# A change to a kernel

A Trainium2 kernel in raw Bass for eight cores. Each change is traced through the code before it is run; then its result is given, and at the end why.

## The inputs

From the reference program:

~~~python
kernel_name = 'mk_recurrent_d1_jaxref_2048_a84446'
def setup_inputs(seed: int = 0):
    np.random.seed(seed)
    _w = jnp.asarray
    def _L0_attn_setup():
        import math
        import jax, jax.numpy as jnp
        import numpy as np
        HID = 2048
        H = 16
        HKV = 8
        D = HID // H
        F = D
        SEQ = 2048
        BATCH = 2
        THETA = 10000.0
        def _rotate_half(x):
            x1, x2 = (x[..., :x.shape[-1] // 2], x[..., x.shape[-1] // 2:])
            return jnp.concatenate((-x2, x1), axis=-1)
        def _softmax_kernel(x, R):
            n = jnp.sqrt(jnp.sum(x * x, axis=-1, keepdims=True))
            x = x / jnp.maximum(n, 1e-06)
            p = jnp.einsum('...d,ed->...e', x, R)
            feats = jnp.concatenate([jnp.sin(p), jnp.cos(p)], axis=-1)
            return feats / math.sqrt(F)
        key = jax.random.key(seed)
        ks = jax.random.split(key, 10)
        s = lambda k, shape, scale=0.02: jax.random.normal(k, shape, dtype=jnp.float32) * scale
        return {'hidden_states': jax.random.normal(ks[0], (BATCH, SEQ, HID), dtype=jnp.float32), 'Wq': s(ks[1], (HID, HID)), 'bq': s(ks[2], (HID,)), 'Wk': s(ks[3], (HKV * D, HID)), 'bk': s(ks[4], (HKV * D,)), 'Wv': s(ks[5], (HKV * D, HID)), 'bv': s(ks[6], (HKV * D,)), 'Wo': s(ks[7], (HID, HID)), 'bo': s(ks[8], (HID,)), 'rand_matrix': jax.random.normal(ks[9], (F // 2, D), dtype=jnp.float32)}
    _L0_attn_in = _L0_attn_setup()
    def _L0_ffn_setup():
        import jax, jax.numpy as jnp
        import numpy as np
        K_TOP = 2
        key = jax.random.key(seed)
        ks = jax.random.split(key, 6)
        s = 0.02
        B, S, H, D = (4, 1024, 2048, 1024)
        E_SH, E_RT = (2, 16)
        return {'x': jax.random.normal(ks[0], (B, S, H), dtype=jnp.float32), 'Wsh_up': jax.random.normal(ks[1], (E_SH, H, D), dtype=jnp.float32) * s, 'Wsh_down': jax.random.normal(ks[2], (E_SH, D, H), dtype=jnp.float32) * s, 'Wrt_up': jax.random.normal(ks[3], (E_RT, H, D), dtype=jnp.float32) * s, 'Wrt_down': jax.random.normal(ks[4], (E_RT, D, H), dtype=jnp.float32) * s, 'W_router': jax.random.normal(ks[5], (H, E_RT), dtype=jnp.float32) * s}
    _L0_ffn_in = _L0_ffn_setup()
    _d = {
        "L0_attn_hidden_states": _L0_attn_in["hidden_states"],
        "L0_attn_Wq": _L0_attn_in["Wq"],
        "L0_attn_bq": _L0_attn_in["bq"],
        "L0_attn_Wk": _L0_attn_in["Wk"],
        "L0_attn_bk": _L0_attn_in["bk"],
        "L0_attn_Wv": _L0_attn_in["Wv"],
        "L0_attn_bv": _L0_attn_in["bv"],
        "L0_attn_Wo": _L0_attn_in["Wo"],
        "L0_attn_bo": _L0_attn_in["bo"],
        "L0_attn_rand_matrix": _L0_attn_in["rand_matrix"],
        "L0_ffn_Wsh_up": _L0_ffn_in["Wsh_up"],
        "L0_ffn_Wsh_down": _L0_ffn_in["Wsh_down"],
        "L0_ffn_Wrt_up": _L0_ffn_in["Wrt_up"],
        "L0_ffn_Wrt_down": _L0_ffn_in["Wrt_down"],
        "L0_ffn_W_router": _L0_ffn_in["W_router"],
    }
    _x0 = _d["L0_attn_hidden_states"]
    _d["L0_attn_hidden_states"] = jax.random.normal(jax.random.fold_in(jax.random.key(seed), 1), (2, 8192, 2048), dtype=_x0.dtype)
    del _x0
    return _d
~~~

## The kernel

This version passes the check below. Parts that the changes do not touch are left out, as marked.

~~~python
import math
from contextlib import ExitStack
import numpy as np
import ml_dtypes
import concourse.bass as bass
import concourse.mybir as mybir
from concourse.bass_utils import run_bass_kernel_spmd
F32 = mybir.dt.float32
I32 = mybir.dt.int32
BF16 = mybir.dt.bfloat16
AF = mybir.ActivationFunctionType
ALU = mybir.AluOpType
AX = mybir.AxisListType
NCORE = 8
HID = 2048
KCN = 16
H = 16
HKV = 8
NHEADS = H + HKV
DFF = 1024
DCN = 8
MCN = 16
NRT = 16
NSH = 2
NE = NSH + NRT
NBLK = 48
HALF = NBLK // 2
PER = 3
FAR = 65536.0
TWO_PI_IN = 6.283184
INV_2PI = 1.0 / 6.283185307179586
MAGIC = 12582912.0
MASKV = 2.0 / 128.0
def build_program(TC=2048):
    NG = TC // 128
    NT = 2 * NG
    ST = 512
    NST = TC // ST
    STG = ST // 16
    SGC = ST // 16
    NOC = H + HKV + HKV
    nc = bass.Bass("TRN2", target_bir_lowering=False)
    def din(n, s, d=F32):
        return nc.dram_tensor(n, s, d, kind="ExternalInput").ap()
    def scratch(n, s, d=BF16):
        return nc.dram_tensor(n, s, d, kind="Internal").ap()
    x_d = din("x", [TC, HID])
    xs_d = din("xs", [TC, HID])
# ... lines 49 to 57 left out
    bv_d = din("bv", [128, 8])
    bo_d = din("bo", [1, HID])
    cos_d = din("cosf", [128, TC])
    sin_d = din("sinf", [128, TC])
    mask_d = din("maskc", [128, 256], BF16)
    id_d = din("identc", [128, 128], BF16)
    pm_d = din("pmat", [128, 128], BF16)
    tri_d = din("tri", [128, 128], BF16)
    num_d = din("num", [128, 66])
    tok_d = din("tok", [128, 512], I32)
    offr_d = din("offr", [128, 1])
    offs_d = din("offs", [128, 1])
    out_d = nc.dram_tensor("out", [TC, HID], F32, kind="ExternalOutput").ap()
    xT_dram = scratch("xT_scr", [NT, 128, HID])
    xtm_dram = scratch("xtm_scr", [TC, HID])
    satt_dram = scratch("satt_scr", [H, NST, 128, ST])
    slot_dram = scratch("slot_scr", [NBLK * 128, 16], I32)
    ysh_dram = scratch("ysh_scr", [TC, HID], F32)
    y_dram = scratch("y_scr", [2 * TC, HID], F32)
    ctx = ExitStack()
    def sbuf(n, s, d, c=ctx):
        return c.enter_context(nc.sbuf_tensor(n, s, d))
    rt_sb = sbuf("rt_sb", [128, 128], BF16)
    wr_sb = sbuf("wr_sb", [128, 256], BF16)
    mask_sb = sbuf("mask_sb", [128, 256], BF16)
# ... lines 83 to 94 left out
    p1 = sbuf("p1", [128, 16], F32)
    p2 = sbuf("p2", [128, 16], F32)
# ... lines 97 to 147 left out
    after = sbuf("after", [128, 16], F32, c2)
# ... lines 149 to 153 left out
    slot[0] = sbuf("slot0", [128, 32768], BF16)
    c4 = ExitStack()
    slot[1] = sbuf("slot1", [128, 32768], BF16, c4)
    c3 = ExitStack()
    xT_sh = [sbuf(f"xT_sh{i}", [128, 8192], BF16, c3) for i in range(2)]
    hT_sh = sbuf("hT_sh", [128, 2 * 8 * 512], BF16, c3)
    y_sh = [sbuf(f"y_sh{i}", [128, HID], F32, c3) for i in range(2)]
    c3.close()
    xg = [sbuf(f"xg{i}", [128, HID], BF16, c4) for i in range(3)]
    xgT = [sbuf(f"xgT{i}", [128, HID], BF16, c4) for i in range(2)]
    hb = [sbuf(f"hb{i}", [128, DFF], BF16, c4) for i in range(2)]
    hT = [sbuf(f"hT{i}", [128, DFF], BF16, c4) for i in range(2)]
    y_b = [sbuf(f"y_b{i}", [128, HID], F32, c4) for i in range(2)]
    c4.close()
    bo_sb = sbuf("bo_sb", [128, HID], F32)
    y1_b = [sbuf(f"y1_b{i}", [128, HID], F32) for i in range(2)]
    y2_b = [sbuf(f"y2_b{i}", [128, HID], F32) for i in range(2)]
    ys_b = [sbuf(f"ys_b{i}", [128, HID], F32) for i in range(2)]
    xr_b = [sbuf(f"xr_b{i}", [128, HID], F32) for i in range(2)]
    at_b = [sbuf(f"at_b{i}", [128, HID], BF16) for i in range(2)]
    at_c = [sbuf(f"at_c{i}", [128, HID], BF16) for i in range(2)]
    sg_b = sbuf("sg_b", [128, HID], F32)
    s_b = sbuf("s_b", [128, HID], F32)
    o_b = [sbuf(f"o_b{i}", [128, HID], F32) for i in range(2)]
    pb = [ctx.enter_context(nc.psum_tensor(f"pb{i}", [128, 512], F32))
          for i in range(8)]
    pbh = [p.bitcast(BF16) for p in pb]
    def sem(n):
        return ctx.enter_context(nc.semaphore(n))
    d_const_sp, d_const_pool, s_set = sem("d_const_sp"), sem("d_const_pool"), sem("s_set")
    d_x = [sem(f"d_x{i}") for i in range(3)]
    d_xT = [sem(f"d_xT{i}") for i in range(2)]
    d_tm = [sem(f"d_tm{i}") for i in range(2)]
# ... lines 187 to 202 left out
    d_xsh = [sem(f"d_xsh{i}") for i in range(2)]
    p_shu, p_shd, a_shg, v_she, a_she = (sem("p_shu"), sem("p_shd"), sem("a_shg"),
                                         sem("v_she"), sem("a_she"))
    d_ysh = [sem(f"d_ysh{i}") for i in range(2)]
    d_xg = [sem(f"d_xg{i}") for i in range(3)]
    p_xT, v_xT, p_used, a_gelu = sem("p_xT"), sem("v_xT"), sem("p_used"), sem("a_gelu")
    p_hT, v_hT, v_y, a_y = sem("p_hT"), sem("v_hT"), sem("v_y"), sem("a_y")
    d_y = [sem(f"d_y{i}") for i in range(2)]
    d_wo = [sem(f"d_wo{i}") for i in range(4)]
    d_bo = sem("d_bo")
    d_y1 = [sem(f"d_y1{i}") for i in range(2)]
    d_y2 = [sem(f"d_y2{i}") for i in range(2)]
    d_ys = [sem(f"d_ys{i}") for i in range(2)]
    d_xr = [sem(f"d_xr{i}") for i in range(2)]
    d_at = [sem(f"d_at{i}") for i in range(2)]
    a_at = sem("a_at")
    p_wo, v_z, a_silu, v_s, v_o, d_out = (sem("p_wo"), sem("v_z"), sem("a_silu"),
                                          sem("v_s"), sem("v_o"), sem("d_out"))
    blk = ctx.enter_context(nc.Block())
    qkv_w = ([(wq_d, i) for i in range(16)] + [(wk_d, i) for i in range(8)]
             + [(wv_d, i) for i in range(8)])
    USE = 8
    def head_of(tensors, st, k):
        t = (tensors[0] if k < H else tensors[1])[st % 2]
        b = (k if k < H else k - H) * ST
        return t[:, b:b + ST]
    GH = 4
    NGH = NHEADS // GH
    def qkv_of(gi, i):
        if gi == NGH:
            return [NGH * 5 + i // 2] if i % 2 else []
        return [gi * 5 + i] + ([gi * 5 + 4] if i == GH - 1 else [])
    def slot_of(b):
        return 0 if b == 0 else 1 if b == NBLK - 1 else 1 - b % 2
    def nth_of(b):
        return (b + 1) // 2 if slot_of(b) == 0 else b // 2 - 1 + b % 2
    def before(b):
        return 0 if b == 1 else NBLK - 2 if b == NBLK - 1 else b - 2
    def list_at(b):
        return nth_of(b) + HALF * slot_of(b)
    def over_e(t):
        return bass.AP(t, 0, [[16, 128], [1, 16], [0, 16]])
    def over_g(t, w=16):
        return bass.AP(t, 0, [[w, 128], [0, 16], [1, 16]])
    def by_e(t):
        return bass.AP(t, 0, [[256, 128], [16, 16], [1, 16]])
    @blk.sync
    def sp_program(y):
        for dst, src in [(mask_sb, mask_d), (id_sb, id_d), (pm_sb, pm_d), (tri_sb, tri_d),
                         (num_sb, num_d), (tok_sb, tok_d),
                         (bq_sb, bq_d), (bk_sb, bk_d), (bv_sb, bv_d),
                         (offr_sb, offr_d), (offs_sb, offs_d)]:
            y.dma_start(out=dst[:], in_=src).then_inc(d_const_sp, 16)
        def ln_store(G):
            if G < NG:
                y.wait_ge(a_nrm, G + 1)
                y.dma_start(out=xtm_dram[G * 128:(G + 1) * 128, :],
                            in_=xn_tm[G % 2][:]).then_inc(d_tm[G % 2], 16)
            y.wait_ge(v_ev, G + 1)
            y.wait_ge(a_ev, G + 1)
            y.dma_start(out=xT_dram[G], in_=xT_st[G % 2][:]).then_inc(d_xT[G % 2], 16)
        for G in range(NT):
            src = xs_d if G < NG else x_d
            g = G % NG
            if G >= 3:
# ... lines 268 to 271 left out
            if G >= 2:
                ln_store(G - 2)
        ln_store(NT - 2)
        ln_store(NT - 1)
        y.wait_ge(s_set, 4)
        y.dma_start(out=bass.AP(slot_dram.tensor, 0, [[NBLK * 16, 128], [1, NBLK * 16]]),
                    in_=zero_sb[:]).then_inc(d_zero, 16)
        def att_store(st):
            y.wait_ge(a_av, (st + 1) * STG)
            dst = bass.AP(satt_dram.tensor, st * 128 * ST,
                          [[ST, 128], [NST * 128 * ST, H], [1, ST]])
            y.dma_start(out=dst, in_=attn_st[:]).then_inc(d_att, 16)
        y.wait_ge(d_xT[0], 16 * NG)
        y.wait_ge(d_xT[1], 16 * NG)
        for st in range(NST):
            if st >= 1:
                y.wait_ge(p_qkv, st * NOC)
            ap = bass.AP(xT_dram.tensor, (NG + st * 4) * 128 * HID,
                         [[HID, 128], [128 * HID, 4], [1, HID]])
            y.dma_start(out=xn_st[:], in_=ap).then_inc(d_xn_in, 16)
            if st >= 1:
                att_store(st - 1)
        att_store(NST - 1)
        y.wait_ge(d_slot, 16 * 32)
        y.dma_start(out=pair_i[:], in_=bass.AP(slot_dram.tensor, 0,
                                              [[16, 128], [128 * 16, NBLK], [1, 1]]),
                    allow_slow_non_contiguous=True).then_inc(d_tokix, 16)
        y.wait_ge(d_att, 16 * NST)
        y.wait_ge(p_av, NST * STG)
        def xsh_load(st):
            if st >= 2:
                y.wait_ge(p_shu, (st - 1) * 16)
            ap = bass.AP(xT_dram.tensor, st * 4 * 128 * HID,
                         [[HID, 128], [128 * HID, 4], [1, HID]])
            y.dma_start(out=xT_sh[st % 2][:], in_=ap).then_inc(d_xsh[st % 2], 16)
        xsh_load(0)
        xsh_load(1)
        for T in range(NG):
            if T % 4 == 0 and 2 <= T // 4 + 1 < NST:
                xsh_load(T // 4 + 1)
            y.wait_ge(v_she, (T + 1) * 2)
            y.wait_ge(a_she, (T + 1) * 2)
            y.dma_start(out=ysh_dram[T * 128:(T + 1) * 128, :],
                        in_=y_sh[T % 2][:]).then_inc(d_ysh[T % 2], 16)
        y.wait_ge(d_y[0], 16 * HALF)
        y.wait_ge(d_y[1], 16 * HALF)
        y.dma_start(out=bo_sb[:], in_=bass.AP(bo_d.tensor, 0, [[0, 128], [1, HID]])
                    ).then_inc(d_bo, 16)
        y.wait_ge(d_ysh[0], 16 * NG // 2)
        y.wait_ge(d_ysh[1], 16 * NG // 2)
        for h in range(H):
            rows = slice(h * 128, (h + 1) * 128)
            if h >= 2:
                y.wait_ge(v_z, 2 * (h - 1))
                y.wait_ge(v_o, 2 * (h - 1))
                y.wait_ge(a_at, h - 1)
            y.dma_start(out=ys_b[h % 2][:], in_=ysh_dram[rows, :]).then_inc(d_ys[h % 2], 16)
            y.dma_start(out=y1_b[h % 2][:], in_=y_dram[rows, :]).then_inc(d_y1[h % 2], 16)
            y.dma_start(out=y2_b[h % 2][:],
                        in_=y_dram[TC + h * 128:TC + (h + 1) * 128, :]).then_inc(d_y2[h % 2], 16)
            y.dma_start(out=xr_b[h % 2][:], in_=xs_d[rows, :]).then_inc(d_xr[h % 2], 16)
            ap = bass.AP(satt_dram.tensor, h * NST * 128 * ST,
                         [[ST, 128], [128 * ST, NST], [1, ST]])
            y.dma_start(out=at_b[h % 2][:], in_=ap).then_inc(d_at[h % 2], 16)
            if h >= 1:
                y.wait_ge(v_o, 2 * h)
                y.dma_start(out=out_d[(h - 1) * 128:h * 128, :],
                            in_=o_b[(h - 1) % 2][:]).then_inc(d_out, 16)
        y.wait_ge(v_o, 2 * H)
        y.dma_start(out=out_d[(H - 1) * 128:H * 128, :],
                    in_=o_b[(H - 1) % 2][:]).then_inc(d_out, 16)
        y.wait_ge(d_out, 16 * H)
    @blk.gpsimd
    def pool_program(g):
        for dst, src in [(wr_sb[:], wr_d), (rt_sb[:, 0:64], rt_d), (rt_sb[:, 64:128], rt_d),
                         (cos_sb[:], cos_d), (sin_sb[:], sin_d)]:
            g.dma_start(out=dst, in_=src).then_inc(d_const_pool, 16)
        g.memset(zero_sb[:], int(FAR)).then_inc(s_set, 1)
        last_row = g.to_reg(NE * 8 * 128 - 1)
        last_token = g.to_reg(TC - 1)
        last_pair = g.to_reg(2 * TC - 1)
        g.wait_ge(d_const_pool, 80)
        def w_load(st, j):
            J = st * NOC + j
            if j >= 3:
                g.wait_ge(p_qkv, J - 2)
            elif st >= 1:
                g.wait_ge(p_qkv, st * NOC)
            wt, oc = qkv_w[j]
            g.dma_start(out=wbuf[j % 3][:], in_=wt[oc]).then_inc(d_w[j % 3], 16)
        def rope_cos(st, k):
            n = st * NHEADS + k
            src = head_of((q_f, k_f), st, k)
            g.wait_ge(a_qkv, st * NOC + k + 1)
            if n >= 8:
                g.wait_ge(p_phi, n - 7)
            g.tensor_mul(sq_b[k % 8][:], src, src).then_inc(g_sq, 1)
            g.tensor_mul(qr_b[k % 8][:], src,
                         cos_sb[:, st * ST:(st + 1) * ST]).then_inc(g_cos, 1)
        for j in range(NOC):
            w_load(0, j)
        for st in range(NST):
# ... lines 374 to 407 left out
        def gather(b):
            if b >= 3:
                g.wait_ge(p_xT, 2 * (b - 2))
            q = list_at(b)
            g.indirect_dma_start(
                out=xg[b % 3][:], out_offset=None, in_=xtm_dram,
                in_offset=bass.IndirectOffsetOnAxis(ap=tokix[:, q:q + 1], axis=0),
                bounds_check=last_token, oob_is_err=False
            ).then_inc(d_xg[b % 3], 16)
        def y_store(b):
            g.wait_ge(v_y, (b + 1) * 2)
            g.wait_ge(a_y, (b + 1) * 2)
            q = list_at(b)
            g.indirect_dma_start(
                out=y_dram, in_=y_b[b % 2][:], in_offset=None,
                out_offset=bass.IndirectOffsetOnAxis(ap=pair_i[:, q:q + 1], axis=0),
                bounds_check=last_pair, oob_is_err=False
            ).then_inc(d_y[b % 2], 16)
        def ex_load(b, c):
            q = list_at(b)
            e = slot_of(b)
            if nth_of(b) >= 1:
                g.wait_ge(p_used, before(b) * USE + c + 1)
            elif c < 4:
                g.wait_ge(p_shu, ((NST - 1) * 2 + e) * 8 + 8)
            else:
                g.wait_ge(p_shd, (NG - 1) * 4 + c - 3)
            g.indirect_dma_start(
                out=slot[e][:, c * 4096:(c + 1) * 4096], out_offset=None,
# ... lines 437 to 455 left out
        for b in [1] + list(range(3, NBLK)):
            if b >= 3:
                y_store(b - 3)
            if b == NBLK - 1:
                gather(b)
                for c in range(4):
                    g.wait_ge(p_used, (NBLK - 3) * USE + 2 * c + 2)
                    g.dma_start(out=slot[0][:, c * 8192:(c + 1) * 8192],
                                in_=wo_d[c]).then_inc(d_wo[c], 16)
# ... lines 465 to 472 left out
    def pe_program(t):
        t.wait_ge(d_const_sp, 16 * 11)
        def logits(G):
            t.wait_ge(v_ev, G + 1)
            t.wait_ge(a_ev, G + 1)
            if G == 0:
                t.wait_ge(d_const_pool, 80)
            if G >= 2:
                t.wait_ge(v_lg, G - 1)
            for kc in range(KCN):
                mm = t.matmul(pb[4 + G % 2][:, 0:16], xT_st[G % 2][:, kc * 128:(kc + 1) * 128],
                              wr_sb[:, kc * 16:(kc + 1) * 16],
                              start=(kc == 0), stop=(kc == KCN - 1))
            mm.then_inc(p_lg, 1)
# ... lines 487 to 505 left out
        def qkv_mm(st, j):
            J = st * NOC + j
# ... lines 508 to 532 left out
        def norm_mm(st, k):
            n = st * NHEADS + k
            t.wait_ge(g_sq, n + 1)
            if k >= 2:
                t.wait_ge(a_ln, n - 1)
            elif st >= 1:
                t.wait_ge(v_vt, st * STG)
            t.matmul(pb[2 + k % 2][:, 0:ST], ones128[:], sq_b[k % 8][:],
                     start=True, stop=True).then_inc(p_nsq, 1)
        def rot_mm(st, k):
            n = st * NHEADS + k
            t.wait_ge(a_qkv, st * NOC + k + 1)
            if k >= 2:
                t.wait_ge(v_rsin, n - 1)
            elif st >= 1:
                t.wait_ge(v_mask, st * STG)
            t.matmul(pb[4 + k % 2][:, 0:ST], pm_sb[:], head_of((q_f, k_f), st, k),
                     start=True, stop=True).then_inc(p_pq, 1)
        for j in range(NOC):
            qkv_mm(0, j)
        for st in range(NST):
# ... lines 554 to 568 left out
            def av_mm(gg):
                m = st * STG + gg
                t.wait_ge(v_mask, m + 1)
                t.wait_ge(v_vt, m + 1)
                if gg >= 2:
                    t.wait_ge(a_av, m - 1)
                t.matmul(pb[6 + gg % 2][:, 0:256], v16_b[gg % 2][:], am_b[gg % 2][:],
                         start=True, stop=True).then_inc(p_av, 1)
# ... lines 577 to 594 left out
        def xpose(b):
            t.wait_ge(d_xg[b % 3], 16 * (b // 3 + 1))
            for hf in range(2):
                if b >= 1:
                    t.wait_ge(v_xT, 2 * (b - 1) + hf + 1)
                for c in range(8):
                    k = hf * 8 + c
                    tr = t.transpose(pbh[hf][:, c * 128:(c + 1) * 128],
                                     xg[b % 3][:, k * 128:(k + 1) * 128], id_sb[:])
                tr.then_inc(p_xT, 1)
        t.wait_ge(a_av, NST * STG)
        t.wait_ge(v_mask, NST * STG)
        for st in range(NST):
            t.wait_ge(d_xsh[st % 2], 16 * (st // 2 + 1))
            for e in range(2):
                for dc in range(DCN):
                    U = (st * 2 + e) * 8 + dc
# ... lines 612 to 625 left out
            for tt in range(4):
                T = st * 4 + tt
                for n in range(4):
                    if T >= 1:
                        t.wait_ge(v_she if n % 2 == 0 else a_she, (T - 1) * 2 + n // 2 + 1)
                    for e in range(2):
                        if T == 0:
                            t.wait_ge(d_ex[e][4 + n], 16)
                        for dc in range(DCN):
                            o = (e * 8 + dc) * 512 + tt * 128
                            w = 16384 + n * 4096 + dc * 512
                            mm = t.matmul(pb[4 + n][:, 0:512], hT_sh[:, o:o + 128],
                                          slot[e][:, w:w + 512],
                                          start=(e == 0 and dc == 0),
                                          stop=(e == 1 and dc == DCN - 1))
                    mm.then_inc(p_shd, 1)
        t.wait_ge(a_shg, NST * 16)
        t.wait_ge(v_she, NG * 2)
        t.wait_ge(a_she, NG * 2)
        for b in range(NBLK):
            e = slot_of(b)
            loaded = 16 * (nth_of(b) + 2)
            t.wait_ge(v_xT, 2 * (b + 1))
            if b >= 1:
                t.wait_ge(v_hT, 2 * b)
            for c in range(4):
                t.wait_ge(d_ex[e][c], loaded)
                for k in range(4):
                    kc = c * 4 + k
                    for hf in range(2):
                        o = kc * 1024 + hf * 512
                        mm = t.matmul(pb[2 + hf][:, 0:512], xgT[b % 2][:, kc * 128:(kc + 1) * 128],
                                      slot[e][:, o:o + 512],
                                      start=(kc == 0), stop=(kc == KCN - 1))
                mm.then_inc(p_used, 1)
            if b + 1 < NBLK:
                xpose(b + 1)
# ... lines 663 to 669 left out
            for n in range(4):
                t.wait_ge(d_ex[e][4 + n], loaded)
                if b >= 1:
                    t.wait_ge(v_y if n % 2 == 0 else a_y, (b - 1) * 2 + n // 2 + 1)
                for dc in range(DCN):
                    if n == 0 and dc % 4 == 0:
                        t.wait_ge(v_hT, 2 * b + dc // 4 + 1)
                    w = 16384 + n * 4096 + dc * 512
                    mm = t.matmul(pb[4 + n][:, 0:512], hT[b % 2][:, dc * 128:(dc + 1) * 128],
                                  slot[e][:, w:w + 512],
                                  start=(dc == 0), stop=(dc == DCN - 1))
                mm.then_inc(p_used, 1)
        t.wait_ge(v_y, NBLK * 2)
        t.wait_ge(a_y, NBLK * 2)
        t.wait_ge(v_hT, NBLK * 2)
        for h in range(H):
            t.wait_ge(a_at, h + 1)
            if h >= 2:
                t.wait_ge(v_s, 4 * (h - 1))
            for kc in range(KCN):
                if h == 0 and kc % 4 == 0:
                    t.wait_ge(d_wo[kc // 4], 16)
                for n in range(4):
                    w = kc * 2048 + n * 512
                    mm = t.matmul(pb[h % 2 * 4 + n][:, 0:512],
                                  at_c[h % 2][:, kc * 128:(kc + 1) * 128],
                                  slot[0][:, w:w + 512],
                                  start=(kc == 0), stop=(kc == KCN - 1))
            mm.then_inc(p_wo, 1)
    @blk.scalar
    def act_program(s):
        s.wait_ge(s_set, 4)
        for G in range(NT + 1):
            if G < NT:
# ... lines 704 to 706 left out
                s.activation(out=st_sd[G % 2][:], in_=st_mv[G % 2][:, 1:2], func=AF.Sqrt,
                             bias=eps_sb[:], scale=1.0).then_inc(a_sq, 1)
            if G >= 1:
                s.wait_ge(p_tr, 2 * (G - 1) + 2)
# ... lines 711 to 713 left out
                s.activation(out=xT_st[(G - 1) % 2][:, 1024:2048],
                             in_=pbh[(G - 1) % 2 * 2 + 1][:, 0:1024], func=AF.Copy,
                             bias=0.0, scale=1.0).then_inc(a_ev, 1)
            if G < NT:
                s.wait_ge(v_rs, 2 * G + 2)
# ... lines 719 to 721 left out
                s.activation(out=xn_tm[G % 2][:], in_=x_tm[G % 3][:], func=AF.Identity,
                             bias=st_nm[G % 2][:], scale=st_rs[G % 2][:]).then_inc(a_nrm, 1)
        s.wait_ge(r_dve, 2)
        s.activation(out=pr[:], in_=lg[:], func=AF.Exp).then_inc(a_exp, 1)
        s.wait_ge(d_const_sp, 16 * 11)
        def qkv_out(st, j):
# ... lines 728 to 739 left out
            s.activation(out=dst, in_=pb[j % 2][:, 0:ST], func=AF.Identity,
                         bias=bias, scale=1.0).then_inc(a_qkv, 1)
        def log_norm(st, k):
            n = st * NHEADS + k
            s.wait_ge(p_nsq, n + 1)
            if n >= 4:
                s.wait_ge(v_turn, n - 3)
            s.activation(out=rn_b[k % 4][:], in_=pb[2 + k % 2][:, 0:ST], func=AF.Ln,
                         bias=eps12_sb[:], scale=1.0).then_inc(a_ln, 1)
        def exp_norm(st, k):
            n = st * NHEADS + k
            s.wait_ge(a_ln, n + 1)
            s.activation(out=rn_b[k % 4][:], in_=rn_b[k % 4][:], func=AF.Exp,
                         scale=-0.5).then_inc(a_rn, 1)
        def sin(st, k):
            n = st * NHEADS + k
            s.wait_ge(v_arg, n + 1)
            if k < H:
                dst = bass.AP(fq, k * 16, [[STG * 256, 128], [256, STG], [1, 16]])
            else:
                dst = bass.AP(fk, (k - H) * 16, [[STG * 128, 128], [128, STG], [1, 16]])
            s.activation(out=dst, in_=rrA[k % 8][:], func=AF.Sin, bias=offs_sb[:],
                         scale=-TWO_PI_IN).then_inc(a_sin, 1)
        for j in range(NOC):
            qkv_out(0, j)
# ... lines 765 to 768 left out
        for st in range(NST):
# ... lines 770 to 789 left out
            for gg in range(STG):
                s.wait_ge(p_av, st * STG + gg + 1)
                s.activation(out=bass.AP(attn_st, gg * 16, [[H * ST, 128], [ST, H], [1, 16]]),
                             in_=pb[6 + gg % 2][:, 0:256], func=AF.Copy, bias=0.0,
                             scale=1.0).then_inc(a_av, 1)
        s.wait_ge(d_att, 16 * NST)
        for st in range(NST):
            for u in range(16):
                U = st * 16 + u
                s.wait_ge(p_shu, U + 1)
                if st >= 1:
                    s.wait_ge(p_shd, st * 16)
                s.activation(out=hT_sh[:, u * 512:(u + 1) * 512], in_=pb[U % 4][:, 0:512],
                             func=AF.Gelu).then_inc(a_shg, 1)
            for tt in range(4):
                T = st * 4 + tt
                if T >= 2:
                    s.wait_ge(d_ysh[T % 2], 16 * (T // 2))
                for n in (1, 3):
                    s.wait_ge(p_shd, T * 4 + n + 1)
                    s.activation(out=y_sh[T % 2][:, n * 512:(n + 1) * 512],
                                 in_=pb[4 + n][:, 0:512], func=AF.Copy, bias=0.0,
                                 scale=1.0).then_inc(a_she, 1)
        s.wait_ge(d_ysh[0], 16 * NG // 2)
        s.wait_ge(d_ysh[1], 16 * NG // 2)
        for b in range(NBLK):
            for hf in range(2):
                s.wait_ge(p_used, b * USE + 4)
                if b >= 2:
                    s.wait_ge(p_hT, 2 * (b - 1))
                s.activation(out=hb[b % 2][:, hf * 512:(hf + 1) * 512], in_=pb[2 + hf][:, 0:512],
                             func=AF.Gelu).then_inc(a_gelu, 1)
            for n in (1, 3):
                s.wait_ge(p_used, b * USE + 5 + n)
                if b >= 2:
                    s.wait_ge(d_y[b % 2], 16 * (b // 2))
                s.activation(out=y_b[b % 2][:, n * 512:(n + 1) * 512],
                             in_=pb[4 + n][:, 0:512], func=AF.Copy, bias=0.0,
                             scale=1.0).then_inc(a_y, 1)
        def at_copy(h):
            s.wait_ge(d_at[h % 2], 16 * (h // 2 + 1))
            if h >= 2:
                s.wait_ge(p_wo, h - 1)
            s.activation(out=at_c[h % 2][:],
                         in_=bass.AP(at_b[h % 2], 0, [[HID, 128], [1, 16], [ST, NST], [16, SGC]]),
                         func=AF.Copy, bias=0.0, scale=1.0).then_inc(a_at, 1)
        at_copy(0)
        for h in range(H):
            if h + 1 < H:
                at_copy(h + 1)
            s.wait_ge(v_z, 2 * (h + 1))
            if h >= 1:
                s.wait_ge(v_o, 2 * h - 1)
            s.activation(out=sg_b[:], in_=ys_b[h % 2][:], func=AF.Silu).then_inc(a_silu, 1)
    @blk.vector
    def dve_program(v):
        v.memset(ones128[:], 1.0).then_inc(s_set, 1)
        v.memset(eps_sb[:], 1e-5).then_inc(s_set, 1)
        v.memset(eps12_sb[:], 1e-12).then_inc(s_set, 1)
        for G in range(NT + 1):
            i = G % 2
            if G < NT:
                v.wait_ge(d_x[G % 3], 16 * (G // 3 + 1))
# ... lines 853 to 859 left out
            if G >= 1:
                P = G - 1
# ... lines 862 to 871 left out
            if G < NT:
# ... lines 873 to 877 left out
                v.scalar_tensor_tensor(st_nm[i][:], st_mv[i][:, 0:1], -1.0, st_rs[i][:],
                                       ALU.mult, ALU.mult).then_inc(v_rs, 1)
        v.wait_ge(d_const_sp, 16 * 11)
        ie_g = bass.AP(num_sb, 0, [[66, 128], [0, 16], [1, 16]])
# ... lines 882 to 889 left out
        v.wait_ge(r_dve, 4)
        v.tensor_tensor(by_e(pr), by_e(pr), over_e(mx), ALU.mult).then_inc(r_dve, 1)
        v.wait_ge(r_dve, 5)
        v.reduce_max(p1[:], by_e(pr), axis=AX.X).then_inc(r_dve, 1)
        v.wait_ge(r_dve, 6)
        v.tensor_tensor(by_e(eq), by_e(pr), over_e(p1), ALU.is_equal).then_inc(r_dve, 1)
        v.wait_ge(r_dve, 7)
        v.tensor_tensor(by_e(eq), by_e(eq), ie_g, ALU.mult).then_inc(r_dve, 1)
        v.wait_ge(r_dve, 8)
        v.tensor_reduce(ix[:], by_e(eq), AX.X, ALU.min).then_inc(r_dve, 1)
        v.wait_ge(r_dve, 9)
        v.tensor_tensor(by_e(m1), ie_g, over_e(ix), ALU.is_equal).then_inc(r_dve, 1)
        v.wait_ge(r_dve, 10)
        v.scalar_tensor_tensor(pr2[:], m1[:], -4.0, pr[:], ALU.mult, ALU.add).then_inc(r_dve, 1)
        v.wait_ge(r_dve, 11)
        v.reduce_max(p2[:], by_e(pr2), axis=AX.X).then_inc(r_dve, 1)
        v.wait_ge(r_dve, 12)
        v.tensor_tensor(by_e(eq), by_e(pr2), over_e(p2), ALU.is_equal).then_inc(r_dve, 1)
        v.wait_ge(r_dve, 13)
        v.tensor_tensor(by_e(eq), by_e(eq), ie_g, ALU.mult).then_inc(r_dve, 1)
        v.wait_ge(r_dve, 14)
        v.tensor_reduce(ix[:], by_e(eq), AX.X, ALU.min).then_inc(r_dve, 1)
# ... lines 912 to 921 left out
        R = 18 + NG
        v.wait_ge(r_dve, R)
        v.tensor_scalar(nb[:], cum[:, NG * 16:(NG + 1) * 16], 1.0 / 128.0, 0.49609375,
                        ALU.mult, ALU.add).then_inc(r_dve, 1)
        v.wait_ge(r_dve, R + 1)
        v.tensor_scalar(nb[:], nb[:], MAGIC, MAGIC, ALU.add, ALU.subtract).then_inc(r_dve, 1)
        v.wait_ge(r_dve, R + 2)
        v.tensor_copy(end[:, 0:1], nb[:, 0:1]).then_inc(r_dve, 1)
# ... lines 930 to 932 left out
        R = R + 18
        v.wait_ge(r_dve, R)
        v.tensor_sub(lim[:], end[:], nb[:]).then_inc(r_dve, 1)
        v.tensor_tensor(eq[:], pb[6][:, 0:256], cum[:, 0:256], ALU.add).then_inc(r_dve, 1)
        v.memset(first[:, 0:1], 0.0).then_inc(r_dve, 1)
        v.wait_ge(r_dve, R + 1)
        v.tensor_scalar(lim[:], lim[:], end[:, 15:16], float(NBLK), ALU.subtract,
                        ALU.add).then_inc(r_dve, 1)
        R = R + 4
        for e in range(1, 16):
# ... lines 943 to 947 left out
        R = R + 27
        v.wait_ge(r_dve, R + 3)
        v.tensor_scalar(nb[:], first[:], 128.0, None, ALU.mult).then_inc(r_dve, 1)
        R = R + 1
        v.wait_ge(r_dve, R + 3)
        v.tensor_tensor(by_e(eq), by_e(eq), over_g(nb), ALU.add).then_inc(r_dve, 1)
        v.wait_ge(r_dve, R + 4)
        v.tensor_mul(m1[:], m1[:], eq[:]).then_inc(r_dve, 1)
# ... lines 956 to 976 left out
        v.tensor_scalar(eb[:], eb[:], 1024.0, num_sb[:, 64:65], ALU.mult,
                        ALU.add).then_inc(r_dve, 1)
        v.wait_ge(r_dve, R + 14)
        v.scalar_tensor_tensor(eb[:], sk[:], FAR, eb[:], ALU.mult, ALU.add).then_inc(r_dve, 1)
        v.wait_ge(r_dve, R + 15)
        v.tensor_copy(widx_i[:], eb[:]).then_inc(v_idx, 1)
        v.wait_ge(d_const_pool, 80)
        for st in range(NST):
            for gi in range(NGH + 1):
                for i in range(GH):
# ... lines 987 to 993 left out
                    if gi >= 1:
# ... lines 995 to 998 left out
                        v.scalar_tensor_tensor(rrA[k2 % 8][:], pb[6 + k2 % 2][:, 0:ST], INV_2PI,
                                               rn_b[k2 % 4][:], ALU.mult,
                                               ALU.mult).then_inc(v_turn, 1)
                        v.wait_ge(v_turn, n2 + 1)
                        if n2 >= 2:
                            v.wait_ge(v_arg, n2 - 1)
                        v.tensor_scalar(kr_b[k2 % 2][:], rrA[k2 % 8][:], offr_sb[:], MAGIC,
                                        ALU.add, ALU.add).then_inc(v_round, 1)
                        v.wait_ge(v_round, n2 + 1)
                        v.scalar_tensor_tensor(rrA[k2 % 8][:], kr_b[k2 % 2][:], MAGIC,
# ... lines 1009 to 1017 left out
        def xT_out(b):
            for hf in range(2):
                v.wait_ge(p_xT, 2 * b + hf + 1)
                if b >= 2:
                    v.wait_ge(p_used, (b - 2) * USE + 4)
                v.tensor_copy(xgT[b % 2][:, hf * 1024:(hf + 1) * 1024],
                              pbh[hf][:, 0:1024]).then_inc(v_xT, 1)
        v.wait_ge(d_att, 16 * NST)
        for T in range(NG):
            if T == NG - 4:
# ... lines 1028 to 1030 left out
                v.tensor_scalar(half_f[:], pair_f[:], float(TC), float(-TC), ALU.is_ge,
                                ALU.mult).then_inc(v_pair, 1)
                v.wait_ge(v_pair, 2)
                v.tensor_add(pair_f[:], pair_f[:], half_f[:]).then_inc(v_pair, 1)
# ... lines 1035 to 1037 left out
            if T >= 2:
                v.wait_ge(d_ysh[T % 2], 16 * (T // 2))
            for n in (0, 2):
                v.wait_ge(p_shd, T * 4 + n + 1)
                v.tensor_copy(y_sh[T % 2][:, n * 512:(n + 1) * 512],
                              pb[4 + n][:, 0:512]).then_inc(v_she, 1)
        v.wait_ge(d_ysh[0], 16 * NG // 2)
        v.wait_ge(d_ysh[1], 16 * NG // 2)
        v.wait_ge(p_shd, NG * 4)
        for b in range(NBLK):
            for hf in range(2):
                v.wait_ge(p_hT, 2 * b + hf + 1)
                if b >= 2:
                    v.wait_ge(p_used, (b - 1) * USE)
                v.tensor_copy(hT[b % 2][:, hf * 512:(hf + 1) * 512],
                              pbh[2 + hf][:, 0:512]).then_inc(v_hT, 1)
            if b + 1 < NBLK:
                xT_out(b + 1)
            for n in (0, 2):
                v.wait_ge(p_used, b * USE + 5 + n)
                if b >= 2:
                    v.wait_ge(d_y[b % 2], 16 * (b // 2))
                v.tensor_copy(y_b[b % 2][:, n * 512:(n + 1) * 512],
                              pb[4 + n][:, 0:512]).then_inc(v_y, 1)
        v.wait_ge(d_bo, 16)
        for h in range(H):
            i = h % 2
            v.wait_ge(d_ys[i], 16 * (h // 2 + 1))
            v.wait_ge(d_y1[i], 16 * (h // 2 + 1))
            v.scalar_tensor_tensor(ys_b[i][:], y1_b[i][:], p1[:, h:h + 1], ys_b[i][:],
                                   ALU.mult, ALU.add).then_inc(v_z, 1)
            v.wait_ge(d_y2[i], 16 * (h // 2 + 1))
            v.wait_ge(v_z, 2 * h + 1)
            v.scalar_tensor_tensor(ys_b[i][:], y2_b[i][:], p2[:, h:h + 1], ys_b[i][:],
                                   ALU.mult, ALU.add).then_inc(v_z, 1)
            v.wait_ge(p_wo, h + 1)
            if h >= 1:
                v.wait_ge(v_o, 2 * h - 1)
            for n in range(4):
                c = slice(n * 512, (n + 1) * 512)
                v.tensor_add(s_b[:, c], pb[i * 4 + n][:, 0:512], bo_sb[:, c]).then_inc(v_s, 1)
            v.wait_ge(v_s, 4 * (h + 1))
            v.wait_ge(a_silu, h + 1)
            if h >= 2:
                v.wait_ge(d_out, 16 * (h - 1))
            v.tensor_mul(o_b[i][:], s_b[:], sg_b[:]).then_inc(v_o, 1)
            v.wait_ge(v_o, 2 * h + 1)
            v.wait_ge(d_xr[i], 16 * (h // 2 + 1))
            v.tensor_add(o_b[i][:], o_b[i][:], xr_b[i][:]).then_inc(v_o, 1)
    nc._kernel_ctx = ctx
    return nc
def _prep_tables(TC, core_id):
    t0 = core_id * TC
    idx = np.arange(t0, t0 + TC)
    pos = (idx % 8192).astype(np.float32)
    expo = (np.arange(0, 128, 2).astype(np.float32) / np.float32(128.0))
    inv_freq = (np.float32(1.0)
                / np.power(np.float32(10000.0), expo)).astype(np.float32)
    freqs = (pos[:, None] * inv_freq[None, :]).astype(np.float32)
    cos64 = np.cos(freqs).T.astype(np.float32)
    sin64 = np.sin(freqs).T.astype(np.float32)
    cosf = np.concatenate([cos64, cos64], axis=0)
    sinf = np.concatenate([sin64, sin64], axis=0)
    return np.ascontiguousarray(cosf), np.ascontiguousarray(sinf)
def _mask16():
    m = np.zeros((128, 256), dtype=np.float32)
    for t in range(16):
        for hk in range(8):
            for h in range(16):
                m[hk * 16 + t, h * 16 + t] = MASKV
    return m.astype(ml_dtypes.bfloat16)
def _pmat():
    p = np.zeros((128, 128), dtype=np.float32)
    for dp in range(64):
        p[dp + 64, dp] = -1.0
    for dp in range(64, 128):
        p[dp - 64, dp] = 1.0
    return p.astype(ml_dtypes.bfloat16)
def scram_rows(core, TC, quad):
    b, qc = core // quad, core % quad
    RPH = quad * TC // 16
    R = TC // 16
    h = np.arange(16)[:, None, None]
    r = np.arange(R)[None, None, :]
    idx = b * quad * TC + h * RPH + qc * R + r
    return idx.reshape(-1)
def host_prepare(inputs, TC=2048, ncores=NCORE, quad=None):
# ... lines 1125 to 1130 left out
    R = np.asarray(inputs["L0_attn_rand_matrix"])
# ... lines 1132 to 1184 left out
def kernel(**inputs):
    TC = 16384 // NCORE
    quad = 4
    in_maps = host_prepare(inputs, TC=TC, quad=quad)
    nc = build_program(TC=TC)
    res = run_bass_kernel_spmd(nc, in_maps, core_ids=list(range(NCORE)))
    out = np.empty((16384, HID), dtype=np.float32)
    for c in range(NCORE):
        out[scram_rows(c, TC, quad)] = res.results[c]["out"]
    return out.reshape(2, 8192, HID)
~~~

## The check

Each version is built for the chip and then run in the instruction-level simulator with its race detector on. The run must end, and the outputs must be finite and agree with the reference within bounds. A version can fail by a data race, a semaphore race, a deadlock, NaN or inf, wrong values, a read of memory that it has not written, or a refusal by the build. The simulator fills memory that was never written with NaN and refuses most reads of bytes that still belong to an earlier tile. The race detector takes semaphore waits and drains, with what follows from them, as order. Queue order serves between TensorE's matmuls and transposes, except in the row-tile case below; on another engine it does not order a compute instruction's write after an earlier compute instruction's read, whatever the distance. It also counts as data races, when nothing orders them, two engines on one PSUM bank and 32-partition quadrant, reads included; two matmuls from different row tiles of one tiling mode into one bank and quadrant; and two Pool instructions in which different Q7 cores both read or both write the same 16 partitions, the cores being counted from each operand's start partition. A wait on an engine's compute instruction covers its earlier compute instructions. Most reads of SBUF or PSUM bytes last written under another tensor's name are refused, padding included.

## Change 1, to the kernel above

~~~diff
--- before.py
+++ after.py
@@ -70,7 +70,7 @@
     out_d = nc.dram_tensor("out", [TC, HID], F32, kind="ExternalOutput").ap()
     xT_dram = scratch("xT_scr", [NT, 128, HID])
     xtm_dram = scratch("xtm_scr", [TC, HID])
-    satt_dram = scratch("satt_scr", [H, NST, 128, ST])
+    satt_dram = scratch("satt_scr", [H, 128, NST * ST])
     slot_dram = scratch("slot_scr", [NBLK * 128, 16], I32)
     ysh_dram = scratch("ysh_scr", [TC, HID], F32)
     y_dram = scratch("y_scr", [2 * TC, HID], F32)
@@ -164,17 +164,21 @@
     hb = [sbuf(f"hb{i}", [128, DFF], BF16, c4) for i in range(2)]
     hT = [sbuf(f"hT{i}", [128, DFF], BF16, c4) for i in range(2)]
     y_b = [sbuf(f"y_b{i}", [128, HID], F32, c4) for i in range(2)]
+    at_b = [sbuf(f"at_b{i}", [128, HID], BF16, c4) for i in range(3)]
+    bo_sb = sbuf("bo_sb", [128, HID], F32, c4)
+    xr_b = [sbuf("xr_b0", [128, HID], F32, c4)]
     c4.close()
-    bo_sb = sbuf("bo_sb", [128, HID], F32)
-    y1_b = [sbuf(f"y1_b{i}", [128, HID], F32) for i in range(2)]
-    y2_b = [sbuf(f"y2_b{i}", [128, HID], F32) for i in range(2)]
-    ys_b = [sbuf(f"ys_b{i}", [128, HID], F32) for i in range(2)]
-    xr_b = [sbuf(f"xr_b{i}", [128, HID], F32) for i in range(2)]
-    at_b = [sbuf(f"at_b{i}", [128, HID], BF16) for i in range(2)]
+    y1_b, y2_b, ys_b = [], [], []
+    for i in range(2):
+        y1_b.append(sbuf(f"y1_b{i}", [128, HID], F32))
+        y2_b.append(sbuf(f"y2_b{i}", [128, HID], F32))
+        ys_b.append(sbuf(f"ys_b{i}", [128, HID], F32))
+    y1_b.append(sbuf("y1_b2", [128, HID], F32))
+    y2_b.append(sbuf("y2_b2", [128, HID], F32))
     at_c = [sbuf(f"at_c{i}", [128, HID], BF16) for i in range(2)]
-    sg_b = sbuf("sg_b", [128, HID], F32)
-    s_b = sbuf("s_b", [128, HID], F32)
-    o_b = [sbuf(f"o_b{i}", [128, HID], F32) for i in range(2)]
+    ys_b.append(sbuf("ys_b2", [128, HID], F32))
+    s_b = [sbuf(f"s_b{i}", [128, HID], F32) for i in range(2)]
+    xr_b.append(sbuf("xr_b1", [128, HID], F32))
     pb = [ctx.enter_context(nc.psum_tensor(f"pb{i}", [128, 512], F32))
           for i in range(8)]
     pbh = [p.bitcast(BF16) for p in pb]
@@ -210,11 +214,11 @@
     d_y = [sem(f"d_y{i}") for i in range(2)]
     d_wo = [sem(f"d_wo{i}") for i in range(4)]
     d_bo = sem("d_bo")
-    d_y1 = [sem(f"d_y1{i}") for i in range(2)]
-    d_y2 = [sem(f"d_y2{i}") for i in range(2)]
-    d_ys = [sem(f"d_ys{i}") for i in range(2)]
+    d_y1 = [sem(f"d_y1{i}") for i in range(3)]
+    d_y2 = [sem(f"d_y2{i}") for i in range(3)]
+    d_ys = [sem(f"d_ys{i}") for i in range(3)]
     d_xr = [sem(f"d_xr{i}") for i in range(2)]
-    d_at = [sem(f"d_at{i}") for i in range(2)]
+    d_at = [sem(f"d_at{i}") for i in range(3)]
     a_at = sem("a_at")
     p_wo, v_z, a_silu, v_s, v_o, d_out = (sem("p_wo"), sem("v_z"), sem("a_silu"),
                                           sem("v_s"), sem("v_o"), sem("d_out"))
@@ -278,8 +282,8 @@
                     in_=zero_sb[:]).then_inc(d_zero, 16)
         def att_store(st):
             y.wait_ge(a_av, (st + 1) * STG)
-            dst = bass.AP(satt_dram.tensor, st * 128 * ST,
-                          [[ST, 128], [NST * 128 * ST, H], [1, ST]])
+            dst = bass.AP(satt_dram.tensor, st * ST,
+                          [[NST * ST, 128], [NST * 128 * ST, H], [1, ST]])
             y.dma_start(out=dst, in_=attn_st[:]).then_inc(d_att, 16)
         y.wait_ge(d_xT[0], 16 * NG)
         y.wait_ge(d_xT[1], 16 * NG)
@@ -313,33 +317,56 @@
             y.wait_ge(a_she, (T + 1) * 2)
             y.dma_start(out=ysh_dram[T * 128:(T + 1) * 128, :],
                         in_=y_sh[T % 2][:]).then_inc(d_ysh[T % 2], 16)
+        def at_load(h):
+            if h >= 3:
+                y.wait_ge(a_at, h - 2)
+            y.dma_start(out=at_b[h % 3][:], in_=satt_dram[h]).then_inc(d_at[h % 3], 16)
+        def xr_load(h):
+            if h >= 2:
+                y.wait_ge(v_o, 2 * (h - 1))
+            y.dma_start(out=xr_b[h % 2][:],
+                        in_=xs_d[h * 128:(h + 1) * 128, :]).then_inc(d_xr[h % 2], 16)
+        def y_load(h):
+            if h >= 3:
+                y.wait_ge(v_z, 2 * (h - 2))
+            rows = slice(h * 128, (h + 1) * 128)
+            rows2 = slice(TC + h * 128, TC + (h + 1) * 128)
+            y.dma_start(out=y1_b[h % 3][:], in_=y_dram[rows, :]).then_inc(d_y1[h % 3], 16)
+            y.dma_start(out=y2_b[h % 3][:], in_=y_dram[rows2, :]).then_inc(d_y2[h % 3], 16)
+        def ys_load(h):
+            if h >= 3:
+                y.wait_ge(v_o, 2 * (h - 2) - 1)
+            y.dma_start(out=ys_b[h % 3][:],
+                        in_=ysh_dram[h * 128:(h + 1) * 128, :]).then_inc(d_ys[h % 3], 16)
+        y.wait_ge(p_shd, NG * 4)
+        y.wait_ge(d_ysh[0], 16 * NG // 2)
+        y.wait_ge(d_ysh[1], 16 * NG // 2)
+        for h in range(3):
+            at_load(h)
+        y.dma_start(out=bo_sb[:], in_=bass.AP(bo_d.tensor, 0, [[0, 128], [1, HID]])
+                    ).then_inc(d_bo, 16)
+        xr_load(0)
+        y.wait_ge(p_used, NBLK * USE)
+        ys_load(0)
+        ys_load(1)
         y.wait_ge(d_y[0], 16 * HALF)
         y.wait_ge(d_y[1], 16 * HALF)
-        y.dma_start(out=bo_sb[:], in_=bass.AP(bo_d.tensor, 0, [[0, 128], [1, HID]])
-                    ).then_inc(d_bo, 16)
-        y.wait_ge(d_ysh[0], 16 * NG // 2)
-        y.wait_ge(d_ysh[1], 16 * NG // 2)
+        y_load(0)
+        y_load(1)
+        xr_load(1)
+        ys_load(2)
+        y_load(2)
         for h in range(H):
-            rows = slice(h * 128, (h + 1) * 128)
-            if h >= 2:
-                y.wait_ge(v_z, 2 * (h - 1))
-                y.wait_ge(v_o, 2 * (h - 1))
-                y.wait_ge(a_at, h - 1)
-            y.dma_start(out=ys_b[h % 2][:], in_=ysh_dram[rows, :]).then_inc(d_ys[h % 2], 16)
-            y.dma_start(out=y1_b[h % 2][:], in_=y_dram[rows, :]).then_inc(d_y1[h % 2], 16)
-            y.dma_start(out=y2_b[h % 2][:],
-                        in_=y_dram[TC + h * 128:TC + (h + 1) * 128, :]).then_inc(d_y2[h % 2], 16)
-            y.dma_start(out=xr_b[h % 2][:], in_=xs_d[rows, :]).then_inc(d_xr[h % 2], 16)
-            ap = bass.AP(satt_dram.tensor, h * NST * 128 * ST,
-                         [[ST, 128], [128 * ST, NST], [1, ST]])
-            y.dma_start(out=at_b[h % 2][:], in_=ap).then_inc(d_at[h % 2], 16)
-            if h >= 1:
-                y.wait_ge(v_o, 2 * h)
-                y.dma_start(out=out_d[(h - 1) * 128:h * 128, :],
-                            in_=o_b[(h - 1) % 2][:]).then_inc(d_out, 16)
-        y.wait_ge(v_o, 2 * H)
-        y.dma_start(out=out_d[(H - 1) * 128:H * 128, :],
-                    in_=o_b[(H - 1) % 2][:]).then_inc(d_out, 16)
+            if h + 3 < H:
+                at_load(h + 3)
+                y_load(h + 3)
+            y.wait_ge(v_o, 2 * (h + 1))
+            y.dma_start(out=out_d[h * 128:(h + 1) * 128, :],
+                        in_=s_b[h % 2][:]).then_inc(d_out, 16)
+            if h + 3 < H:
+                ys_load(h + 3)
+            if h + 2 < H:
+                xr_load(h + 2)
         y.wait_ge(d_out, 16 * H)
     @blk.gpsimd
     def pool_program(g):
@@ -679,11 +706,13 @@
                                   slot[e][:, w:w + 512],
                                   start=(dc == 0), stop=(dc == DCN - 1))
                 mm.then_inc(p_used, 1)
-        t.wait_ge(v_y, NBLK * 2)
-        t.wait_ge(a_y, NBLK * 2)
+        t.wait_ge(v_xT, NBLK * 2)
         t.wait_ge(v_hT, NBLK * 2)
         for h in range(H):
             t.wait_ge(a_at, h + 1)
+            if h == 1:
+                t.wait_ge(v_y, NBLK * 2)
+                t.wait_ge(a_y, NBLK * 2)
             if h >= 2:
                 t.wait_ge(v_s, 4 * (h - 1))
             for kc in range(KCN):
@@ -810,6 +839,13 @@
                     s.activation(out=y_sh[T % 2][:, n * 512:(n + 1) * 512],
                                  in_=pb[4 + n][:, 0:512], func=AF.Copy, bias=0.0,
                                  scale=1.0).then_inc(a_she, 1)
+        def at_copy(h):
+            s.wait_ge(d_at[h % 3], 16 * (h // 3 + 1))
+            if h >= 2:
+                s.wait_ge(p_wo, h - 1)
+            s.activation(out=at_c[h % 2][:],
+                         in_=bass.AP(at_b[h % 3], 0, [[HID, 128], [1, 16], [ST, NST], [16, SGC]]),
+                         func=AF.Copy, bias=0.0, scale=1.0).then_inc(a_at, 1)
         s.wait_ge(d_ysh[0], 16 * NG // 2)
         s.wait_ge(d_ysh[1], 16 * NG // 2)
         for b in range(NBLK):
@@ -819,6 +855,10 @@
                     s.wait_ge(p_hT, 2 * (b - 1))
                 s.activation(out=hb[b % 2][:, hf * 512:(hf + 1) * 512], in_=pb[2 + hf][:, 0:512],
                              func=AF.Gelu).then_inc(a_gelu, 1)
+            if b == NBLK - 1:
+                s.wait_ge(p_xT, 2 * NBLK)
+                at_copy(0)
+                at_copy(1)
             for n in (1, 3):
                 s.wait_ge(p_used, b * USE + 5 + n)
                 if b >= 2:
@@ -826,21 +866,11 @@
                 s.activation(out=y_b[b % 2][:, n * 512:(n + 1) * 512],
                              in_=pb[4 + n][:, 0:512], func=AF.Copy, bias=0.0,
                              scale=1.0).then_inc(a_y, 1)
-        def at_copy(h):
-            s.wait_ge(d_at[h % 2], 16 * (h // 2 + 1))
-            if h >= 2:
-                s.wait_ge(p_wo, h - 1)
-            s.activation(out=at_c[h % 2][:],
-                         in_=bass.AP(at_b[h % 2], 0, [[HID, 128], [1, 16], [ST, NST], [16, SGC]]),
-                         func=AF.Copy, bias=0.0, scale=1.0).then_inc(a_at, 1)
-        at_copy(0)
         for h in range(H):
-            if h + 1 < H:
-                at_copy(h + 1)
             s.wait_ge(v_z, 2 * (h + 1))
-            if h >= 1:
-                s.wait_ge(v_o, 2 * h - 1)
-            s.activation(out=sg_b[:], in_=ys_b[h % 2][:], func=AF.Silu).then_inc(a_silu, 1)
+            s.activation(out=ys_b[h % 3][:], in_=ys_b[h % 3][:], func=AF.Silu).then_inc(a_silu, 1)
+            if h + 2 < H:
+                at_copy(h + 2)
     @blk.vector
     def dve_program(v):
         v.memset(ones128[:], 1.0).then_inc(s_set, 1)
@@ -1059,31 +1089,34 @@
                     v.wait_ge(d_y[b % 2], 16 * (b // 2))
                 v.tensor_copy(y_b[b % 2][:, n * 512:(n + 1) * 512],
                               pb[4 + n][:, 0:512]).then_inc(v_y, 1)
+        def z_sum(h):
+            i = h % 3
+            v.wait_ge(d_ys[i], 16 * (h // 3 + 1))
+            v.wait_ge(d_y1[i], 16 * (h // 3 + 1))
+            v.scalar_tensor_tensor(ys_b[i][:], y1_b[i][:], p1[:, h:h + 1], ys_b[i][:],
+                                   ALU.mult, ALU.add).then_inc(v_z, 1)
+            v.wait_ge(d_y2[i], 16 * (h // 3 + 1))
+            v.wait_ge(v_z, 2 * h + 1)
+            v.scalar_tensor_tensor(ys_b[i][:], y2_b[i][:], p2[:, h:h + 1], ys_b[i][:],
+                                   ALU.mult, ALU.add).then_inc(v_z, 1)
+        z_sum(0)
         v.wait_ge(d_bo, 16)
         for h in range(H):
             i = h % 2
-            v.wait_ge(d_ys[i], 16 * (h // 2 + 1))
-            v.wait_ge(d_y1[i], 16 * (h // 2 + 1))
-            v.scalar_tensor_tensor(ys_b[i][:], y1_b[i][:], p1[:, h:h + 1], ys_b[i][:],
-                                   ALU.mult, ALU.add).then_inc(v_z, 1)
-            v.wait_ge(d_y2[i], 16 * (h // 2 + 1))
-            v.wait_ge(v_z, 2 * h + 1)
-            v.scalar_tensor_tensor(ys_b[i][:], y2_b[i][:], p2[:, h:h + 1], ys_b[i][:],
-                                   ALU.mult, ALU.add).then_inc(v_z, 1)
+            if h + 1 < H:
+                z_sum(h + 1)
             v.wait_ge(p_wo, h + 1)
-            if h >= 1:
-                v.wait_ge(v_o, 2 * h - 1)
+            if h >= 2:
+                v.wait_ge(d_out, 16 * (h - 1))
             for n in range(4):
                 c = slice(n * 512, (n + 1) * 512)
-                v.tensor_add(s_b[:, c], pb[i * 4 + n][:, 0:512], bo_sb[:, c]).then_inc(v_s, 1)
+                v.tensor_add(s_b[i][:, c], pb[i * 4 + n][:, 0:512], bo_sb[:, c]).then_inc(v_s, 1)
             v.wait_ge(v_s, 4 * (h + 1))
             v.wait_ge(a_silu, h + 1)
-            if h >= 2:
-                v.wait_ge(d_out, 16 * (h - 1))
-            v.tensor_mul(o_b[i][:], s_b[:], sg_b[:]).then_inc(v_o, 1)
+            v.tensor_mul(s_b[i][:], s_b[i][:], ys_b[h % 3][:]).then_inc(v_o, 1)
             v.wait_ge(v_o, 2 * h + 1)
             v.wait_ge(d_xr[i], 16 * (h // 2 + 1))
-            v.tensor_add(o_b[i][:], o_b[i][:], xr_b[i][:]).then_inc(v_o, 1)
+            v.tensor_add(s_b[i][:], s_b[i][:], xr_b[i][:]).then_inc(v_o, 1)
     nc._kernel_ctx = ctx
     return nc
 def _prep_tables(TC, core_id):
~~~

### Trace

1. Hunks in order.
 - `satt_dram` reshaped to `[H, 128, NST * ST]`.
 - SBUF: `at_b` ×3, `bo_sb` and `xr_b0` move into `c4`. `y1_b`, `y2_b` and `ys_b` grow to 3, `s_b` to 2, and `sg_b` and `o_b` go.
 - Semaphores: `d_y1`, `d_y2`, `d_ys` and `d_at` grow to 3 each.
 - `att_store`: new destination strides.
 - SP tail: new loaders, new order, `p_shd` and `p_used` waits, store from `s_b`.
 - PE: `v_xT` wait before the last phase; `v_y`/`a_y` moved to h == 1.
 - ACT: `at_copy(0)` and `at_copy(1)` inside block 47; Silu in place; `at_copy(h + 2)` after it.
 - DVE: `z_sum` one head ahead; mul and add in place in `s_b`.

2. Scratch layout. The store has offset `st * ST`, partition step 2048, head step 4·128·512 = 262144 and run 512. A head of the new shape is 128·2048 = 262144 elements, so column st·512+j of row p is hit. `satt_dram[h]` loads [128, 2048], which gives `at_b` column st·512+j. The old load gave the same column, so the `at_copy` pattern `[1,16],[ST,NST],[16,SGC]` still reads what it expects. SP passed `y.wait_ge(d_att, 16 * NST)` before any load. Values match.

3. Address map, KiB from the start of `slot1`, taking allocation as a stack.
 - `c4`: slot1 0–64, xg 64–76, xgT 76–84, hb 84–88, hT 88–92, y_b 92–108, at_b 108–120, bo 120–128, xr_b0 128–136.
 - `c3`: xT_sh 64–96, hT_sh 96–112, y_sh 112–128.
 - After `c4.close()`: y1_0 0–8, y2_0 8–16, ys_0 16–24, y1_1 24–32, y2_1 32–40, ys_1 40–48, y1_2 48–56, y2_2 56–64, at_c 64–72, ys_2 72–80, s_b0 80–88, s_b1 88–96, xr_b1 96–104.
 The final tensors end at 104, below at_b, so no two live tensors of the last phase share bytes. The peak of this part rises from 128 to 136, plus 64 for slot0. The permanent tensors are partly left out, so the total cannot be formed.

4. Do the early loads hit live bytes? at_b covers the tail of hT_sh and y_sh0; bo covers y_sh1. SP waits `p_shd` NG*4 (last read of hT_sh) and both `d_ysh` at 128 (last reads of y_sh) before `at_load(0)`. During the block loop nothing writes 108–136. xr_b0 at 128–136 lies over whatever earlier phases held there. PE reached `p_shd` only after `a_av` and `v_mask` at NST*STG, and SP itself waited `d_att`, `d_slot` and `p_av`. The printed attention work is therefore behind it; the tenants there are partly left out.

5. Loads into slot1. `ys_load(0)`, `ys_load(1)` and `y_load(0..2)` write 0–64. Blocks 46 and 47 both use slot 1 (`slot_of(46)` = 1-0 = 1). `y.wait_ge(p_used, NBLK * USE)` = 384 stands before all of them, and PE waited `d_ex` for every weight chunk, so weight loads are also complete.

6. The other overlays.
 - ys_b2 over xg2 and xgT0: after p_used 384, which follows every transpose of xg and every matmul on xgT on PE.
 - xr_b1 at 96–104 over y_b0 and y_b1: `xr_load(1)` stands after `d_y` 384 on both, so all 48 scatters are done.
 - at_c0 and at_c1 over xg0 and xg1: ACT waits `p_xT` 96, the last transpose; PE had waited each `d_xg`.
 - s_b0 over xgT1 and hb: DVE first waits `p_wo` 1, behind all PE reads.
 - s_b1 over hT and y_b0: besides `p_wo`, the y_b0 scatter must be finished. `z_sum(0)` waits `d_y1[0]`, whose load SP issued after its `d_y` waits. That chain covers it.

7. Was a wait lost with PE's moved `v_y`/`a_y`? h = 0 writes banks 0–3. Banks 0 and 1 are read by `xT_out`, covered by `v_xT` 96. Banks 2 and 3 are read by gelu and the hT copies; `a_at` 1 follows gelu 47 on ACT, and `v_hT` 96 covers DVE. Banks 4–7 are first written at h = 1, after `v_y` and `a_y` 96. h = 2 waits `v_s` 4, h = 3 waits `v_s` 8, and h = 15 waits 56 (adds of head 13). No bank is shared.

8. Three-slot rings.
 - h = 3: `y_load` waits `v_z` 2 (`z_sum(0)` finished), `at_load` waits `a_at` 1, `ys_load` waits `v_o` 1 (mul of head 0).
 - h = 9: `v_z` 14, `a_at` 7, `v_o` 13; all belong to head 6, the slot's tenant.
 - h = 15: `v_z` 26, `a_at` 13, `v_o` 25; head 12.
 Each semaphore's next DMA is issued after the consumer of the previous one ran, so `16 * (h // 3 + 1)` is met by one set of increments. Slot 0 gets heads 0, 3, …, 15, six loads, wait 96. `d_xr` h = 2 waits `v_o` 2, also after its consumer.

9. In-place Silu: ACT waits `v_z` 2(h+1), the mul waits `a_silu` h+1, and the next `ys_load` waits that mul. The removed `v_o` wait protected the single `sg_b`, which no longer exists. `s_b` reuse: h ≥ 2 waits `d_out` 16(h-1), now moved before the adds that first overwrite `s_b[i]`. The mul waits `v_s`, the add waits `v_o` 2h+1, and the store waits 2(h+1).

10. `d_out` is one semaphore. At DVE h = 2 the wait for 16 can coincide with store 1 in flight, since store 1 needs only `v_o` 4. The Trainium skill's DMA page warns that two DMAs in flight on one semaphore can fill each other's counts. Is that new? Earlier, store 1 also went out after `v_o` 4 while DVE at h = 2 waited 16, on the same queue, and the check accepted that. The pair of increments and the threshold are unchanged. What changed is the wait's place in DVE's program and the buffer, which is now also the add's target. It remains the weakest point, though nothing printed makes it worse.

11. Deadlock. SP issues `at_load(0..2)` before blocking on `p_used`, so ACT's `at_copy(0)` and `at_copy(1)` in block 47 have their data. Those copies follow both gelus, so PE can proceed to the hT transposes; `p_xT` 96 arises in PE's block 46. Tail, h = 0: DVE needs z(0), z(1) and `p_wo` 1; PE needs `a_at` 1; ACT's `at_copy(2)` needs `p_wo` 1. DVE h = 2 needs z(3), whose loads SP issues in its iteration 0 after `v_o` 2. In a middle trip, h = 7, z(8) loads went out at SP iteration 5 after `v_o` 12. At h = 15 there is no z or load, and the store takes `d_out` to 256. SP's `y_load(h + 3)` needs `v_z` 2(h+1), which DVE passes before `v_o` 2(h+1). No cycle.

12. First writers and operands. Each y1, y2, ys, xr, at_b and bo is filled by DMA under its own name before its wait passes; at_c comes from ACT and s_b from the adds. DVE operands start at partition 0, with at most one PSUM input. Four semaphores are added.

13. Weighing. No fault follows from the printed lines. The riskiest new access is `xr_load(1)`/`s_b1` over y_b, closed by `y.wait_ge(d_y[0], 16 * HALF)` and its twin, carried to DVE by `d_y1[0]`. Left over are the 8 KiB of growth against an unseen total, the unseen tenants at 128–136, and the `d_out` count of step 10. The forecast is that the version passes.

Verdict before the run: it passes the check (chance of passing: 85 in 100).

### Result

The version failed with a semaphore race.

~~~text
SemaphoreRace: SP (I-521) increments semaphore 218:d_out from 224 to 240 and is not ordered after DVE (I-22138)'s wait for it >= 224, which can be met by SP (I-517) (incremented it to 224) and also by this update: on hardware the wait may pass after either.
~~~

## Trying a fix

Step 10 named this fault but dismissed it. DVE's wait for 224 is the one at h = 15, `16 * (h - 1)`; I-517 stores head 13 and I-521 stores head 14, raising `d_out` to 240. A count per `s_b` buffer separates them at every head.

~~~diff
--- before.py
+++ after.py
@@ -222,5 +222,6 @@
     a_at = sem("a_at")
     p_wo, v_z, a_silu, v_s, v_o, d_out = (sem("p_wo"), sem("v_z"), sem("a_silu"),
-                                          sem("v_s"), sem("v_o"), sem("d_out"))
+                                          sem("v_s"), sem("v_o"),
+                                          [sem(f"d_out{i}") for i in range(2)])
     blk = ctx.enter_context(nc.Block())
     qkv_w = ([(wq_d, i) for i in range(16)] + [(wk_d, i) for i in range(8)]
@@ -363,10 +364,11 @@
             y.wait_ge(v_o, 2 * (h + 1))
             y.dma_start(out=out_d[h * 128:(h + 1) * 128, :],
-                        in_=s_b[h % 2][:]).then_inc(d_out, 16)
+                        in_=s_b[h % 2][:]).then_inc(d_out[h % 2], 16)
             if h + 3 < H:
                 ys_load(h + 3)
             if h + 2 < H:
                 xr_load(h + 2)
-        y.wait_ge(d_out, 16 * H)
+        y.wait_ge(d_out[0], 16 * H // 2)
+        y.wait_ge(d_out[1], 16 * H // 2)
     @blk.gpsimd
     def pool_program(g):
@@ -1108,5 +1110,5 @@
             v.wait_ge(p_wo, h + 1)
             if h >= 2:
-                v.wait_ge(d_out, 16 * (h - 1))
+                v.wait_ge(d_out[i], 16 * (h // 2))
             for n in range(4):
                 c = slice(n * 512, (n + 1) * 512)
~~~

At h = 15 DVE waits for 112 on the odd count, met by heads 1 to 13. Head 15's store is the next increment there and needs `v_o` 32, which follows that wait. The same holds from h = 2 on. SP ends on 128 for each count. One semaphore is added. A second fault hidden behind this one is the main risk; the printed rings and overlays show none, and the build already accepted the memory. Chance of passing: 88 in 100.

The patched version passed the check.

The pass confirms that a count per `s_b` buffer removes the reported race and that the check finds nothing more; the version was not run on a chip. It cures the fault: the next increment on each count is held behind DVE's wait. It costs one semaphore and gives up no overlap and no part of the change.

## Why change 1 failed

For a wait for at least a count, an increment that the wait did not count is safe when it is ordered after the wait, or after the increments that the wait counted. Store 14's is ordered after neither: it needs only `v_o` 30, which DVE gives before its wait at `h` = 15, and SP never waits for store 13 before issuing it. Before the change, DVE first waited for head `h`'s loads, queued behind store `h - 2`; that likely vouched for the older store. On a chip (not run), the Trainium skill's DMA page implies, the adds could overwrite `s_b[1]` while store 13 still reads it.

The trace in hindsight. Step 10 is false where it ends: "nothing printed makes it worse". Its line "The pair of increments and the threshold are unchanged." is true but does not settle the point. It rested on the earlier version's pass without asking what protected that version. There DVE at head `h` waited `d_ys`, `d_y1` and `d_y2` for the same head before the `d_out` wait, at `h` = 15 too. After the change, `z_sum(h + 1)` still waits on `ys_load(h + 1)`, queued behind store `h - 2`, for `h` = 2 to 14. At 15 `if h + 1 < H:` skips it, and `xr_load(15)`, queued behind store 13, is awaited only later. Likely that is why only the last wait was named. Step 10 tried only `h` = 2; the last trip would have shown the gap. The patched version needs no such load between the stores.

Step 11 misplaces two loads: `y_load(8)` precedes SP's wait for `v_o` 12 and `y_load(3)` precedes the wait for `v_o` 2; only the `ys_load` calls follow them. Its finding of no cycle stands.

To carry over. When a change prefetches loads or reorders them against stores that share one completion semaphore, check for each wait, the last trip included, whether the next store's increment is ordered after the wait or after the increments that the wait counts, and what the old load waits had guaranteed. One semaphore per store buffer removes the question when the next store from that buffer is held until the engine that waits on the semaphore has passed its wait.
